# A change to a kernel

A Trainium2 kernel in Tile. Each change is traced through the code before it is run; then its result is given, and at the end why.

## The inputs

From the reference program:

~~~python
kernel_name = 'mk_conv_seq_d1_conv_nchw384_a830e4'
def setup_inputs(seed: int = 0):
    np.random.seed(seed)
    _w = jnp.asarray
    def _rec_inputs():
        import jax
        import jax.numpy as jnp
        _gk = jax.random.key(seed)
        x = -0.0005058 + 1 * jax.random.normal(jax.random.fold_in(_gk, 1), (4, 384, 48, 48), jnp.float32)
        return x
    x = _rec_inputs()
    def _L0_conv_setup():
        import jax, jax.numpy as jnp
        import numpy as np
        from jax import lax
        DIM = 384
        NUM_HEADS = 8
        HEAD_DIM = DIM // NUM_HEADS
        KS = 7
        LN_EPS = 1e-06
        BN_EPS = 1e-05
        def _layernorm(t, g, b):
            mu = jnp.mean(t, axis=-1, keepdims=True)
            var = jnp.mean(jnp.square(t - mu), axis=-1, keepdims=True)
            return (t - mu) * lax.rsqrt(var + LN_EPS) * g + b
        key = jax.random.key(seed)
        ks = jax.random.split(key, 8)
        B, C, H, W = (4, DIM, 48, 48)
        x = jax.random.normal(ks[0], (B, C, H, W), dtype=jnp.float32)
        conv_w = jax.random.normal(ks[1], (C, 1, KS, KS), dtype=jnp.float32) * (1.0 / KS)
        bn_gamma = jnp.ones((C,), jnp.float32)
        bn_beta = jnp.zeros((C,), jnp.float32)
        bn_mean = jnp.zeros((C,), jnp.float32)
        bn_var = jnp.ones((C,), jnp.float32)
        ln_gamma = jnp.ones((C,), jnp.float32)
        ln_beta = jnp.zeros((C,), jnp.float32)
        qkv_w = jax.random.normal(ks[2], (3 * C, C), dtype=jnp.float32) * C ** (-0.5)
        qkv_b = jnp.zeros((3 * C,), jnp.float32)
        proj_w = jax.random.normal(ks[3], (C, C), dtype=jnp.float32) * C ** (-0.5)
        proj_b = jnp.zeros((C,), jnp.float32)
        return dict(x=x, conv_w=conv_w, bn_gamma=bn_gamma, bn_beta=bn_beta, bn_mean=bn_mean, bn_var=bn_var, ln_gamma=ln_gamma, ln_beta=ln_beta, qkv_w=qkv_w, qkv_b=qkv_b, proj_w=proj_w, proj_b=proj_b)
    _L0_conv_all = _L0_conv_setup()
    _L0_conv_in = {k: v for k, v in _L0_conv_all.items() if k in ('conv_w', 'bn_gamma', 'bn_beta', 'bn_mean', 'bn_var', 'ln_gamma', 'ln_beta', 'qkv_w', 'qkv_b', 'proj_w', 'proj_b', )}
    del _L0_conv_all
    return {
        "x": x,
        "L0_conv_conv_w": _L0_conv_in["conv_w"],
        "L0_conv_bn_gamma": _L0_conv_in["bn_gamma"],
        "L0_conv_bn_beta": _L0_conv_in["bn_beta"],
        "L0_conv_bn_mean": _L0_conv_in["bn_mean"],
        "L0_conv_bn_var": _L0_conv_in["bn_var"],
        "L0_conv_ln_gamma": _L0_conv_in["ln_gamma"],
        "L0_conv_ln_beta": _L0_conv_in["ln_beta"],
        "L0_conv_qkv_w": _L0_conv_in["qkv_w"],
        "L0_conv_qkv_b": _L0_conv_in["qkv_b"],
        "L0_conv_proj_w": _L0_conv_in["proj_w"],
        "L0_conv_proj_b": _L0_conv_in["proj_b"],
    }
~~~

## The kernel

This version passes the check below. Parts that the changes do not touch are left out, as marked.

~~~python
from collections import deque
from contextlib import ExitStack
from itertools import chain, cycle
import concourse.bass as bass
import concourse.tile as tile
from concourse import mybir
from concourse.masks import make_identity
from concourse._compat import with_exitstack
F32 = mybir.dt.float32
AF = mybir.ActivationFunctionType
ALU = mybir.AluOpType
AX = mybir.AxisListType
P = 128
NH = 8
HD = 48
KS = 7
LN_EPS = 1e-6
BN_EPS = 1e-5
SAFE = 1e15
RG = 8
BATCH = 6
# ... lines 22 to 28 stand in the diff
    tails = a[288:384].rearrange("(h c r) f -> h r c f", h=2, c=3)
    return [(0, heads[0]), (48, tails[0]), (64, heads[1]), (112, tails[1])]
@with_exitstack
def unshifted_pass(
    ctx: ExitStack,
    tc: tile.TileContext,
    x: bass.AP,
    conv_w: bass.AP,
    bn: bass.AP,
    ln: bass.AP,
    ln_pair: bass.AP,
    qk_b: bass.AP,
    v_b: bass.AP,
    qkv_wT: bass.AP,
    proj_wT: bass.AP,
    proj_b: bass.AP,
    out: bass.AP,
    inside: bass.AP,
    judge,
):
    nc = tc.nc
    B, C, N = x.shape
    W = 48
    H = N // W
    CC = C // P
    G = RG * W
    NG = N // G
    NB = G // P
    NP = NH // 2
    KB = N // P
    SCALE = float(HD) ** -0.5
    HA = HD + 1
    NT = B * NG
    PAD = KS // 2
    const = ctx.enter_context(tc.tile_pool(name="const", bufs=1))
# ... lines 64 to 78 stand in the diff
        for p0, piece in segments(src):
            by = tails if tails and p0 % 64 else queue
            by.dma_start(out=dst[p0 : p0 + piece.shape[0]], in_=piece)
    xn = {}
    def load_x(b, g):
        t = big.tile([P, CC, G], F32, tag=f"xn{g}", name=f"xn{b}_{g}")
        load_packed(t, x[b, :, g * G : (g + 1) * G])
        xn[b, g] = t
    slabs = {}
    def load_slab(b, g, tails=None):
        first, end = max(0, g * RG - PAD), min(H, (g + 1) * RG + PAD)
        t = work.tile([P, CC, (RG + 2 * PAD) * W], F32, tag="slab", name=f"slab{b}_{g}")
        load_packed(t[:, :, 0 : (end - first) * W], x[b, :, first * W : end * W], tails=tails)
        slabs[b, g] = (t, first, end)
    loads = ExitStack()
    loads.enter_context(
# ... lines 95 to 98 left out
    natural = const.tile([P, CC, T0 + 3], F32, tag="natural", name="natural")
    norms = const.tile([P, 6, CC], F32, tag="norms", name="norms")
    vec = const.tile([P, CC, T0 + 3], F32, tag="vec", name="vec")
    cw, shift, gain, beta = vec[:, :, 0:T0], vec[:, :, T0], vec[:, :, T0 + 1], vec[:, :, T0 + 2]
    inv = const.tile([P, CC], F32, tag="inv", name="inv")
    neg_half = const.tile([P, CC], F32, tag="neg_half", name="neg_half")
    qk_vec = const.tile([P, 2, CC], F32, tag="qk_vec", name="qk_vec")
    vbp = const.tile([P, CC, 1], F32, tag="vbp", name="vbp")
    pb = const.tile([P, CC], F32, tag="pb", name="pb")
    ident = const.tile([P, P], F32, tag="ident", name="ident")
    mean_w = const.tile([P, P], F32, tag="mean_w", name="mean_w")
    eps = const.tile([P, 1], F32, tag="eps", name="eps")
    nc.gpsimd.memset(neg_half, -0.5)
    make_identity(nc, ident)
    nc.gpsimd.memset(mean_w, 1.0 / C)
# ... lines 114 to 116 left out
    taps_in = big.tile([P, CC, T0], F32, tag="kt0", name="taps_in")
    nc.scalar.dma_start(out=taps_in, in_=conv_w)
    load_slab(0, 0)
    load_x(0, 0)
    nc.gpsimd.tensor_scalar_add(inv, norms[:, 3], BN_EPS)
    nc.gpsimd.tensor_tensor(inv, inv, neg_half, ALU.pow)
    nc.vector.tensor_copy(natural[:, :, T0 + 1 :], norms[:, 4:6].rearrange("p v c -> p c v"))
    nc.vector.tensor_mul(inv, inv, norms[:, 0])
    nc.vector.tensor_mul(natural[:, :, T0], norms[:, 2], inv)
    nc.vector.tensor_sub(natural[:, :, T0], norms[:, 1], natural[:, :, T0])
    for c in range(CC):
        nc.vector.tensor_scalar(
            natural[:, c, 0:T0], taps_in[:, c], inv[:, c : c + 1], None, ALU.mult
        )
    queues = cycle((nc.gpsimd, nc.scalar, nc.gpsimd))
    for c in range(CC):
        for r, n, first in ((0, HD, 0), (64, HD, 1), (48, 16, 6), (112, 16, 7)):
            head = first + 2 * c if first < 6 else first
            ch = head * HD + (16 * c if first >= 6 else 0)
            while n:
                part = min(n, P - ch % P)
                next(queues).dma_start(
                    out=vec[r : r + part, c, :],
                    in_=natural[ch % P : ch % P + part, ch // P, :],
                )
                r, n, ch = r + part, n - part, ch + part
    w_qk = const.tile([P, CC, 2, CC, P], F32, tag="w_qk", name="w_qk")
# ... lines 144 to 150 stand in the diff
    ]
    load_packed(w_v, qkv_wT[:, 2 * C :])
    load_packed(staged[1], qkv_wT[:, C : 2 * C])
    load_packed(staged[0], qkv_wT[:, 0:C])
    load_x(0, 1)
    for g in range(2, NG):
        load_x(0, g)
    with nc.allow_non_contiguous_dma(reason="a few vectors, once"):
        for j in range(2):
# ... lines 160 to 166 left out
    nc.gpsimd.dma_start(out=pb, in_=proj_b)
    load_packed(w_o, proj_wT)
# ... lines 169 to 171 left out
    def window(slab, a, g, first, end, c, tap):
        dy, dx = tap // KS - PAD, tap % KS - PAD
        r0, r1 = max(g * RG, -dy), min((g + 1) * RG, H - dy)
        c0, c1 = max(0, -dx), min(W, W - dx)
        if r0 >= r1:
            return None
        img = slab[:, c, : (end - first) * W].rearrange("p (h w) -> p h w", w=W)
        a = a.rearrange("p (h w) -> p h w", w=W)
        return (
            img[:, r0 + dy - first : r1 + dy - first, c0 + dx : c1 + dx],
            a[:, r0 - g * RG : r1 - g * RG, c0:c1],
        )
    def conv_ops(t):
        b, g = divmod(t, NG)
        if t + 1 < NT:
            load_slab(*divmod(t + 1, NG))
        slab, first, end = slabs[b, g]
        acc = work.tile([P, CC, G], F32, tag="acc", name=f"acc{t}", bufs=3)
# ... lines 190 to 192 left out
        for i, tap in enumerate(taps):
            for c in range(CC) if t or i >= PE_TAPS else range(1, CC):
                part = window(slab, acc[:, c, :], g, first, end, c, tap)
                if not part:
                    continue
                src, dst = part
                weight = cw[:, c, tap : tap + 1]
                if tap == taps[0]:
                    nc.vector.tensor_scalar(
                        dst, src, weight, shift[:, c : c + 1], ALU.mult, ALU.add
                    )
                else:
                    nc.vector.scalar_tensor_tensor(dst, src, weight, dst, ALU.mult, ALU.add)
                yield
    def diagonal(i):
        return diagonals[i // 6].rearrange("p i f -> p (i f)")[:, i % 6 * P : i % 6 * P + P]
# ... lines 209 to 220 stand in the diff
    def norm_slots(t):
        return (6, 9) if t else (8, 10)
# ... lines 223 to 237 stand in the diff
            time -= {(5, 1): 2.3, (6, 1): 2.2, (7, 1): 2.3, (9, 0): 0.4, (10, 0): 4.5}.get(
                (s, half), 0.0
            )
        return max(0.3, time)
    def spare_at_keys(g, h):
        time = 4.6 - {0: 0.6, 4: 1.2}.get(h, 0.0)
        if g < NG - X_LATER:
            time -= {0: 2.3, 2: 2.2, 4: 2.3}.get(h, 0.0)
        if 0 < g <= NG - X_LATER:
            time -= {1: 0.4, 3: 2.6}.get(h, 0.0)
        return time - {(1, 1): 2.7, (2, 1): 1.4}.get((g, h), 0.0)
    points, room = [], []
    for t in range(NT):
# ... lines 251 to 253 left out
        points += [("slot", t, s, h) for s in range(NSLOT) for h in range(2)]
        room += [spare(t, s, h) for s in range(NSLOT) for h in range(2)]
    each = CC * KS * KS
    due = [
        (points.index(("slot", t - 1, norm_slots(t - 1)[0], 0)), t * each) for t in range(1, NT)
    ]
    share = {}
    def plan(done):
        done = float(done)
        given = round(done)
        for i, point in enumerate(points):
            ahead = [(sum(room[i:end]), n - done) for end, n in due if end > i]
            rate = max((n / time for time, n in ahead[: 2 * NG]), default=0.0)
# ... lines 267 to 269 left out
    def convolve(*point):
        for _ in range(share[point]):
            next(stream)
    few = G // 32
    def spread(s):
        return s.rearrange("p (k i) -> p k i", i=1).to_broadcast([P, few, 32])
    class Norm:
        def __init__(self, src):
            self.src = src
# ... lines 279 to 284 stand in the diff
        def sum(self):
            self.add(self.src)
# ... lines 287 to 296 stand in the diff
        def root(self):
            y, u = self.buf[:, 1, :], self.buf[:, 2, :]
            nc.scalar.activation(u, self.m, AF.Ln, bias=eps)
            nc.scalar.activation(y, u, AF.Exp, scale=-0.5)
            nc.scalar.activation(u, y, AF.Square)
        def newton(self):
            y, u = self.buf[:, 1, :], self.buf[:, 2, :]
            nc.vector.scalar_tensor_tensor(u, self.m, eps, u, ALU.add, ALU.mult)
            nc.vector.scalar_tensor_tensor(u, u, -1.0, y, ALU.add, ALU.mult)
            nc.vector.scalar_tensor_tensor(y, u, -0.5, y, ALU.mult, ALU.add)
            return over_chunks(y)
        def out(self):
            part = work.tile([P, few], F32, tag="part", name="part")
            parts = dram.tile([32, 4, few], F32, tag="parts", name="parts")
            self.four = work.tile([P, 4 * few], F32, tag="four", name="four")
            nc.vector.transpose(self.buf[:, 1, :], self.buf[:, 0, :])
            nc.vector.tensor_reduce(
                part, self.buf[:, 1, :].rearrange("p (k i) -> p k i", i=32), AX.X, ALU.add
            )
            nc.sync.dma_start(out=parts.rearrange("i q k -> q i k"), in_=part)
            nc.sync.dma_start(
                out=self.four,
                in_=parts.rearrange("i q k -> i (q k)")
                .rearrange("(o i) f -> o i f", o=1)
                .to_broadcast([4, 32, 4 * few]),
            )
        def few_in(self):
            self.v = work.tile([P, few], F32, tag="few", name="few")
            nc.vector.tensor_reduce(
                self.v, self.four.rearrange("p (q k) -> p k q", k=few), AX.X, ALU.add
            )
        def few_centre(self):
            self.few_in()
            m = self.buf[:, 2, :]
            nc.vector.transpose(m, spread(self.v))
            nc.vector.scalar_tensor_tensor(
                self.src, over_chunks(m), -1.0 / C, self.src, ALU.mult, ALU.add
            )
        def few_variance(self):
            self.few_in()
            nc.vector.tensor_scalar(self.v, self.v, 1.0 / C, LN_EPS, ALU.mult, ALU.add)
        def few_root(self):
            self.y = work.tile([P, few], F32, tag="few_y", name="few_y")
            self.u = work.tile([P, few], F32, tag="few_u", name="few_u")
            nc.scalar.activation(self.u, self.v, AF.Ln)
            nc.scalar.activation(self.y, self.u, AF.Exp, scale=-0.5)
            nc.scalar.activation(self.u, self.y, AF.Square)
        def few_newton(self):
            u, y = self.u, self.y
            nc.vector.tensor_mul(u, u, self.v)
            nc.vector.scalar_tensor_tensor(u, u, -1.0, y, ALU.add, ALU.mult)
            nc.vector.scalar_tensor_tensor(y, u, -0.5, y, ALU.mult, ALU.add)
            nc.vector.transpose(self.buf[:, 2, :], spread(y))
            return over_chunks(self.buf[:, 2, :])
        def scale(self, rs):
            nc.vector.tensor_mul(self.src, self.src, rs)
    def project(dst, weights, src, n=G):
        for c in range(CC):
            nc.tensor.matmul(dst, lhsT=weights(c), rhs=src(c), start=c == 0, stop=c == CC - 1)
    def gather_tails(dst, src):
        for c in range(CC):
            for r in (0, 64):
                nc.sync.dma_start(
                    out=dst[r + 16 * c : r + 16 * c + 16], in_=src[r + HD : r + 64, c, :]
                )
    keys, values = {}, {}
    def from_x(b, g, before=None, ao=None):
        src = xn[b, g]
        k = big.tile([P, CC, G], F32, tag=f"k{g}", name=f"k{b}_{g}")
        k3 = big.tile([P, G], F32, tag=f"kt{g}", name=f"kt{b}_{g}")
        v = big.tile([P, NB, NH, HA], F32, tag=f"v{g}", name=f"v{b}_{g}")
        keys[b, g], values[b, g] = (k, k3), v
        nc.gpsimd.memset(v[:, :, :, HD:HA], 1.0)
        queries_of_group = []
        def value(blk, r):
            project(
                r[:, :C],
                lambda c: src[:, c, blk * P : (blk + 1) * P],
                lambda c: w_v[:, c, :],
            )
            yield
            nc.scalar.copy(v[:, blk, :, 0:HD], r[:, :C].rearrange("p (h d) -> p h d", d=HD))
            yield
        def key(u, r):
            project(r[:, :G], lambda c: w_qk[:, c, 1, u, :], lambda c: src[:, c, :])
            yield
# ... lines 383 to 385 left out
            if u == CC - 1:
                gather_tails(k3, k)
            yield
        def query(u, r):
            project(r[:, :G], lambda c: w_qk[:, c, 0, u, :], lambda c: src[:, c, :])
            queries_of_group.append(r)
            yield
            if u == CC - 1:
                for i, q in enumerate(queries_of_group):
                    nc.scalar.activation(
                        src[:, i, :], q[:, :G], AF.Identity, bias=qkb[:, 0, i : i + 1]
                    )
            yield
        def output(co, r):
            project(r[:, :G], lambda c: w_o[:, c, co * P : (co + 1) * P], lambda c: ao[:, c, :])
            yield
            finish(before, co, r[:, :G])
            yield
        todo = [(value, i) for i in range(NB)] + [(key, i) for i in range(CC)]
        todo += [(query, i) for i in range(CC)]
# ... lines 406 to 412 stand in the diff
                next(step)
            yield
# ... lines 415 to 423 stand in the diff
                lambda c: staged[i][:, c, :] if i < 2 else w_v[:, c, :],
            )
    def rows_out(some):
        row = work.tile([P, C, CC], F32, tag="rb", name="row", bufs=1)
        row = row.rearrange("p c n -> p (c n)")[0:1, 0 : C * len(some)]
        row = row.rearrange("o (c n) -> o c n", n=len(some))
        for j, i in enumerate(some):
            nc.scalar.copy(row[:, :, j], rows[i])
        bias = dram.tile([C, len(some)], F32, tag=f"bias{some[0]}", name="bias", bufs=1)
        columns = const.tile(
            [P, CC, len(some)], F32, tag=f"columns{some[0]}", name=f"columns{some[0]}"
        )
        nc.scalar.dma_start(out=bias.rearrange("(o c) i -> o c i", o=1), in_=row)
        with nc.allow_non_contiguous_dma(reason="a few vectors, once"):
# ... lines 438 to 444 left out
        tails = staged[i][:, c, 288:384].rearrange("p (h u r) -> p h u r", h=2, r=16)
        for h in range(2):
            w = w_qk[:, c, i, :, 64 * h : 64 * h + 64]
            nc.scalar.mul(w[:, :, 0:HD], heads[:, :, h, :], gain[:, c : c + 1])
            nc.scalar.mul(w[:, :, HD:64], tails[:, h, :, :], gain[:, c : c + 1])
    def key_bias(columns):
        nc.vector.tensor_add(qkb[:, 1, :], qk_vec[:, 1, :], columns[:, :, 0])
        nc.vector.tensor_add(vbp, vbp, columns[:, :, 1:2])
    def query_bias(columns):
# ... lines 454 to 467 stand in the diff
        nc.vector.tensor_mul(acc, acc, rs)
    def query_end(t):
        acc = accs.pop(t)
        q = xn[divmod(t, NG)]
        q3 = work.tile([P, G], F32, tag="qt", name=f"qt{t}")
        queries[t] = q, q3
        for c in range(CC):
            nc.vector.scalar_tensor_tensor(
# ... lines 476 to 488 stand in the diff
            den = dram.tile([NH, G], F32, tag="den", name=f"den{t}")
# ... lines 490 to 546 stand in the diff
        residuals[t] = xr
    held = {}
    def hold(t):
# ... lines 550 to 563 stand in the diff
        nc.vector.scalar_tensor_tensor(
            xr[:, co, :], m, pb[:, co : co + 1], xr[:, co, :], ALU.add, ALU.add
        )
# ... lines 567 to 608 stand in the diff
        nonlocal n_first
        n_first += n
        for _ in range(n):
# ... lines 612 to 618 stand in the diff
    norm = Norm(xn[0, 0])
    norm.mean_of(norm.src)
    first_products(1)
    shift_rows((2, 1))
    convolve_first(4)
    norm.centre()
    norm.squares()
    columns = rows_out((1, 2))
    convolve_first(4)
    norm.mean_of(norm.buf)
    norm.root()
# ... lines 630 to 634 left out
    norm.scale(norm.newton())
    for c in range(CC):
        scale_rows(1, c)
    for g in range(NG):
        last = g == NG - 1
        making = from_x(0, g)
        next(making)
        if g == 0:
            scale_rows(0, 0)
        convolve_first(10 if last else 4)
        if g == 0:
            add_products()
        norm = Norm(accs[0] if last else xn[0, g + 1])
        norm.sum()
        if g == 0:
            key_bias(columns)
        if last:
            next(making)
        norm.mean()
        convolve_first(3)
        norm.centre()
        norm.squares()
        next(making)
# ... lines 658 to 661 left out
        norm.sum_squares()
        norm.mean()
        norm.root()
        next(making)
        if g == 0:
            query_bias(columns_q)
        next(making)
        next(making, None)
        convolve_first(5 if last else 13)
        if last:
            local_end(0, norm.newton())
            query_end(0)
        else:
            norm.scale(norm.newton())
    plan(n_first - (each - PE_TAPS))
# ... lines 677 to 684 stand in the diff
                before = t - NG + gk
                load_residual(before)
                making = from_x(b, gk, before, ao if gk < NG - 1 else outputs[before][0])
                new = X_LATER + gk if X_LATER + gk < NG else None
                old = norms_x.get(gk - 1)
                next(making)
                convolve("kv", t, gk, 0)
                if new is not None:
                    norms_x[gk] = Norm(xn[b, new])
                    norms_x[gk].sum()
                    norms_x[gk].out()
                next(making)
# ... lines 697 to 699 left out
                if gk == 1:
                    query_end(t)
                    rb = divide(t - 1)
                if gk == 2:
                    last_ao = outputs[t - 1][0]
                    nc.vector.tensor_mul(last_ao, last_ao, rb)
                convolve("kv", t, gk, 1)
                next(making)
                convolve("kv", t, gk, 2)
                if new is not None:
                    norms_x[gk].few_centre()
                    norms_x[gk].squares()
                next(making)
                convolve("kv", t, gk, 3)
                if old:
                    old.scale(old.few_newton())
                next(making)
                convolve("kv", t, gk, 4)
                if new is not None:
                    norms_x[gk].sum_squares()
                    norms_x[gk].out()
                next(making)
                if gk < NG - 2:
                    ao = fetch(before + 1)
        following = t + 1 < NT
        next_image = b + 1 < B
# ... lines 726 to 756 stand in the diff
                local_end(t + 1, norm.few_newton() if t else norm.newton())
# ... lines 758 to 766 stand in the diff
                norm.few_variance()
            convolve("slot", t, s, 0)
# ... lines 769 to 779 stand in the diff
                norm.few_root() if t else norm.root()
            if s == first and t == 0:
                norm.centre()
            convolve("slot", t, s, 1)
            if coming and s == X_SLOTS[0]:
# ... lines 785 to 798 stand in the diff
                norm_x.out()
            if coming and s == X_SLOTS[0] + 1:
                norm_x.sum_squares()
                norm_x.out()
            if following and s == first - 1:
                norm = Norm(accs[t + 1])
                norm.sum()
                if t:
                    norm.out()
            if following and s == first + 1:
# ... lines 809 to 852 stand in the diff
    with tc.tile_pool(name="keep", bufs=1) as keep:
        inside = keep.tile([P, few], F32, tag="inside", name="inside")
        outside = keep.tile([P, few], F32, tag="outside", name="outside")
        ones = keep.tile([P, 1], F32, tag="ones_col", name="ones_col")
        total = keep.tile([1, 1], F32, tag="total", name="total")
        flag = keep.tile([1, 1], mybir.dt.int32, tag="flag", name="flag")
        counts = []
        nc.vector.memset(inside, 1.0)
        nc.vector.memset(ones, 1.0)
        def count(m):
            nc.vector.tensor_scalar(outside, inside, 0.5, None, ALU.is_lt)
            counts.append(m[0:1, :few])
            nc.tensor.matmul(counts[0], lhsT=ones, rhs=outside, start=True, stop=True)
        def decide():
            nc.vector.tensor_reduce(total, counts[0], AX.X, ALU.add)
            nc.vector.tensor_copy(flag, total)
        unshifted_pass(tc, *args, inside, (count, decide))
# ... lines 870 to 873 left out
def shifted_pass(
    ctx: ExitStack,
    tc: tile.TileContext,
    x: bass.AP,
    conv_w: bass.AP,
    bn: bass.AP,
    ln: bass.AP,
    ln_pair: bass.AP,
    qk_b: bass.AP,
    v_b: bass.AP,
    qkv_wT: bass.AP,
    proj_wT: bass.AP,
    proj_b: bass.AP,
    out: bass.AP,
):
    nc = tc.nc
    B, C, N = x.shape
    W = 48
    H = N // W
    CC = C // P
    G = RG * W
    NG = N // G
    NB = G // P
    NP = NH // 2
    KB = N // P
    SCALE = float(HD) ** -0.5
    HA = HD + 1
    KP = 64 + HA
    const = ctx.enter_context(tc.tile_pool(name="const", bufs=1))
    work = ctx.enter_context(tc.tile_pool(name="work", bufs=2))
    kv = ctx.enter_context(tc.tile_pool(name="kv", bufs=NG + 1))
    ps_s = ctx.enter_context(tc.tile_pool(name="ps_s", bufs=2, space=bass.MemoryType.PSUM))
    ps_o = ctx.enter_context(tc.tile_pool(name="ps_o", bufs=1, space=bass.MemoryType.PSUM))
    ps_m = ctx.enter_context(tc.tile_pool(name="ps_m", bufs=3, space=bass.MemoryType.PSUM))
    def psum():
        return ps_m.tile([P, 512], F32, tag="m", name="pm")
    x_tiles = {}
    def load_x(b):
        t = const.tile([P, CC, N], F32, tag="x", name=f"x{b}")
        for c in range(CC):
            nc.sync.dma_start(out=t[:, c, :], in_=x[b, c * P : (c + 1) * P, :])
        x_tiles[b] = t
    load_x(0)
    ident = const.tile([P, P], F32, tag="ident", name="ident")
# ... lines 918 to 927 left out
    pb = load("pb", proj_b, [P, CC])
# ... lines 929 to 943 left out
    w_o = const.tile([P, CC, C], F32, tag="w_o", name="w_o")
    nc.gpsimd.memset(w_qk, 0.0)
    for c in range(CC):
        rows = qkv_wT[c * P : (c + 1) * P, :]
# ... lines 948 to 954 left out
    inv = const.tile([P, CC], F32, tag="inv", name="inv")
    shift = const.tile([P, CC], F32, tag="shift", name="shift")
# ... lines 957 to 968 left out
        for blk in range(NB):
# ... lines 970 to 974 left out
        for blk in range(NB):
# ... lines 976 to 982 left out
        for blk in range(NB):
# ... lines 984 to 992 left out
    def x_normalized(b, g):
        xs = x_tiles[b]
        kept = {}
        def dst(xt, blk):
# ... lines 997 to 1002 left out
        for c in range(CC):
# ... lines 1004 to 1008 left out
            nc.scalar.activation(
# ... lines 1010 to 1013 left out
                scale=ln_sb[:, 0, c : c + 1],
# ... lines 1015 to 1028 left out
    keys, values = {}, {}
# ... lines 1030 to 1037 left out
        for blk in range(NB):
# ... lines 1039 to 1053 left out
        keys[b, g], values[b, g] = k, v
    taps = sorted(range(KS * KS), key=lambda t: t != KS * KS // 2)
    queries, residuals = {}, {}
    def q_part(b, g):
        xs = x_tiles[b]
        xr = work.tile([P, CC, G], F32, tag="xr", name=f"xr{b}_{g}")
# ... lines 1060 to 1062 left out
        for c in range(CC):
            img = xs[:, c, :].rearrange("p (h w) -> p h w", w=W)
            a = acc[:, c, :].rearrange("p (h w) -> p h w", w=W)
            for t in taps:
# ... lines 1067 to 1071 left out
                src = img[:, r0 + dy : r1 + dy, c0 + dx : c1 + dx]
                dst = a[:, r0 - g * RG : r1 - g * RG, c0:c1]
# ... lines 1074 to 1107 left out
    def max_part(b, g, p):
        q = queries[b, g][p]
        part = work.tile([P, 2 * NB, NG], F32, tag="part", name="part")
        for blk in range(NB):
# ... lines 1112 to 1126 left out
        nc.vector.tensor_reduce(neg, part, AX.X, ALU.max, negate=True)
# ... lines 1128 to 1138 left out
    outputs = {}
    def pair_output(b, g, p, osb):
        if p == 0:
            outputs[b, g] = work.tile([P, NB, NH, HD], F32, tag="ao", name="ao", bufs=1)
        ao = outputs[b, g]
        tp = psum()
        ot = tp[:, :G].rearrange("p (t h d) -> p t h d", t=NB, h=2)
        for blk in range(NB):
# ... lines 1147 to 1151 left out
        rden = work.tile([P, NB, 2, 1], F32, tag="rden", name="rden")
# ... lines 1153 to 1159 left out
    def group_output(b, g):
        ao = outputs.pop((b, g))
        xr = residuals.pop((b, g))
# ... lines 1163 to 1173 left out
        for co in range(CC):
# ... lines 1175 to 1192 left out
        for _ in range(n):
# ... lines 1194 to 1201 left out
    def finish():
        while behind:
            advance(1)
    def attention(b, g, p, ahead, units):
# ... lines 1206 to 1209 left out
        def weigh(kb, pt):
            for j in range(2):
                r = 64 * j
                nc.tensor.matmul(
                    o[r : r + HA, :G],
                    lhsT=values[b, kb // NB][:, kb % NB, 2 * p + j, :],
                    rhs=pt[:, j, :],
                    start=kb == 0,
                    stop=kb == KB - 1,
                )
        last = None
        for kb in range(KB):
            s = ps_s.tile([P, 2, 512], F32, tag="s", name="s")
            blk = kb % NB
# ... lines 1224 to 1232 left out
            pt = work.tile([P, 2, G], F32, tag="pt", name="pt", bufs=3)
# ... lines 1234 to 1238 left out
            last = (kb, pt)
# ... lines 1240 to 1254 left out
        for _ in max_part(b, 0, 0):
# ... lines 1256 to 1278 left out
def kernel(**inputs):
# ... lines 1280 to 1283 left out
    B, C, H, W = x.shape
# ... lines 1285 to 1306 left out
    for name, a in laid.items():
        a = np.ascontiguousarray(a)
        arrays[f"in_{name}_dram"] = a
        args.append(
            nc.dram_tensor(
# ... lines 1312 to 1314 left out
    args.append(nc.dram_tensor("out_0_dram", (B, C, H * W), F32, kind="ExternalOutput").ap())
# ... lines 1316 to 1319 left out
~~~

## The check

Each version is built for the chip and then run in the instruction-level simulator with its race detector on. The run must end, and the outputs must be finite and agree with the reference within bounds. A version can fail by a data race, a semaphore race, a deadlock, NaN or inf, wrong values, a read of memory that it has not written, or a refusal by the build. The simulator fills memory that was never written with NaN and refuses most reads of bytes that still belong to an earlier tile. Tile gives a tile its slot at its first write; tiles of one tag take their slots in the order in which the code first writes them, while other ready work may be reordered; a deadlock over slots is found when the kernel is built.

## Change 1, to the kernel above

~~~diff
--- before.py
+++ after.py
@@ -22,7 +22,8 @@
 NSLOT = 12
 X_SLOTS = 4, 7
 X_LATER = 3
-OUT_SLOTS = 5, 8, 10
+OUT_SLOT = 4
+LAG = 2
 PE_TAPS = 10
 def segments(a: bass.AP):
     heads = a[0:288].rearrange("(c h d) f -> h d c f", c=3, h=2)
@@ -64,15 +65,17 @@
     big = ctx.enter_context(tc.tile_pool(name="big", bufs=1))
     work = ctx.enter_context(tc.tile_pool(name="work", bufs=2))
     dram = ctx.enter_context(tc.tile_pool(name="dram", bufs=2, space=bass.MemoryType.DRAM))
-    ps_r = ctx.enter_context(tc.tile_pool(name="ps_r", bufs=3, space=bass.MemoryType.PSUM))
-    ps_o = ctx.enter_context(tc.tile_pool(name="ps_o", bufs=1, space=bass.MemoryType.PSUM))
-    ps_m = ctx.enter_context(tc.tile_pool(name="ps_m", bufs=1, space=bass.MemoryType.PSUM))
+    ps_r = ctx.enter_context(tc.tile_pool(name="ps_r", bufs=2, space=bass.MemoryType.PSUM))
+    ps_o = ctx.enter_context(tc.tile_pool(name="ps_o", bufs=2, space=bass.MemoryType.PSUM))
     engines = {mybir.EngineType.PE, mybir.EngineType.DVE, mybir.EngineType.Activation}
     ctx.enter_context(tc.manual_schedule(engines=engines))
     def ring():
         return ps_r.tile([P, 2, 512], F32, tag="r", name="r")
-    def bank():
-        return ps_m.tile([P, 512], F32, tag="m", name="m")
+    def accumulator():
+        return ps_o.tile([P, 2, 512], F32, tag="o", name="o")
+    either = cycle((accumulator, ring))
+    def two_banks():
+        return next(either)()
     def over_chunks(a):
         return a.rearrange("p (o g) -> p o g", o=1).to_broadcast([P, CC, G])
     def load_packed(dst, src, queue=nc.sync, tails=None):
@@ -144,7 +147,7 @@
     w_v = const.tile([P, CC, C], F32, tag="w_v", name="w_v")
     w_o = const.tile([P, CC, C], F32, tag="w_o", name="w_o")
     diagonals = [
-        work.tile([P, 2, C], F32, tag="pt", name="pt", bufs=9) for _ in range(-(-PE_TAPS // 6))
+        work.tile([P, 2, C], F32, tag="pt", name="pt", bufs=5) for _ in range(-(-PE_TAPS // 6))
     ]
     staged = [
         big.tile([P, CC, C], F32, tag=f"k{NG - 1 - i}", name=f"staged{i}") for i in range(2)
@@ -209,12 +212,13 @@
     def make_diagonals():
         for i, tap in enumerate(taps[:PE_TAPS]):
             nc.scalar.mul(diagonal(i), ident, cw[:, 0, tap : tap + 1])
+    first_sum = accumulator()[:, 0, :G]
     coming_products = deque(enumerate(taps[:PE_TAPS]))
     def first_products(n):
         slab, first, end = slabs[0, 0]
         for _ in range(n):
             i, tap = coming_products.popleft()
-            src, part = window(slab, sums[:, :G], 0, first, end, 0, tap)
+            src, part = window(slab, first_sum, 0, first, end, 0, tap)
             nc.tensor.matmul(
                 part, lhsT=diagonal(i), rhs=src, start=i == 0, stop=i == PE_TAPS - 1
             )
@@ -223,15 +227,13 @@
     def spare(t, s, half):
         b, g = divmod(t, NG)
         first, second = norm_slots(t)
-        time = 4.0
+        time = 3.8 - (0.7 if s % 3 == 0 and half else 0.0)
         if b + 1 < B and g >= X_LATER:
             time -= {(3, 1): 2.3, (4, 1): 2.2, (5, 1): 2.3, (7, 0): 0.4, (8, 0): 2.6}.get(
                 (s, half), 0.0
             )
         if g:
             time -= {(2, 0): 0.7, (4, 1): 1.4}.get((s, half), 0.0)
-            if b == B - 1 and s in OUT_SLOTS:
-                time += -0.6 if half else 2.1
         if t == 0:
             time -= {(7, 1): 1.1, (8, 1): 1.4, (9, 1): 1.1, (11, 0): 5.0}.get((s, half), 0.0)
         elif t + 1 < NT:
@@ -279,6 +281,11 @@
             self.buf = work.tile([P, CC, G], F32, tag="sq", name="sq")
         def squares(self):
             nc.scalar.activation(self.buf, self.src, AF.Square)
+        def square_jobs(self):
+            for c in range(CC):
+                yield lambda c=c: nc.scalar.activation(
+                    self.buf[:, c, :], self.src[:, c, :], AF.Square
+                )
         def add(self, src):
             nc.vector.tensor_add(self.buf[:, 0, :], src[:, 0, :], src[:, 1, :])
             nc.vector.tensor_add(self.buf[:, 0, :], self.buf[:, 0, :], src[:, 2, :])
@@ -287,10 +294,15 @@
         def sum_squares(self):
             self.add(self.buf)
         def mean(self):
-            self.m = bank()[:, :G]
+            self.m = two_banks()[:, 0, :G]
             nc.tensor.matmul(self.m, lhsT=mean_w, rhs=self.buf[:, 0, :], start=True, stop=True)
+        def mean_kept(self):
+            m = ring()[:, 0, :G]
+            nc.tensor.matmul(m, lhsT=mean_w, rhs=self.buf[:, 0, :], start=True, stop=True)
+            self.m = self.buf[:, 0, :]
+            nc.scalar.copy(self.m, m)
         def mean_of(self, src):
-            self.m = bank()[:, :G]
+            self.m = two_banks()[:, 0, :G]
             project(self.m, lambda c: mean_w, lambda c: src[:, c, :])
         def centre(self):
             nc.vector.tensor_sub(self.src, self.src, over_chunks(self.m))
@@ -406,7 +418,7 @@
         if ao is not None:
             todo += [(output, i) for i in range(CC)]
         while todo:
-            r = ring()
+            r = two_banks()
             steps = [f(i, r[:, j, :]) for j, (f, i) in enumerate(todo[:2])]
             todo = todo[2:]
             for step in steps + steps:
@@ -415,9 +427,9 @@
     qkb = const.tile([P, 2, CC], F32, tag="qkb", name="qkb")
     rows = [None] * CC
     def shift_rows(some):
-        r = ring() if len(some) > 1 else None
+        r = two_banks()
         for j, i in enumerate(some):
-            rows[i] = bank()[0:1, :C] if r is None else r[0:1, j, :C]
+            rows[i] = r[0:1, j, :C]
             project(
                 rows[i],
                 lambda c: beta[:, c : c + 1],
@@ -454,14 +466,16 @@
         nc.vector.tensor_add(qkb[:, 0, :], qk_vec[:, 0, :], columns[:, :, 0])
         nc.vector.tensor_add(qkb[:, 0, :], qkb[:, 0, :], beta)
     def output_bias():
-        m = bank()
+        m = ring()[:, 0, 0:CC]
         for co in range(CC):
             project(
                 m[:, co : co + 1],
                 lambda c: w_o[:, c, co * P : (co + 1) * P],
                 lambda c: vbp[:, c, :],
             )
-        nc.vector.tensor_add(pb, pb, m[:, 0:CC])
+        added = const.tile([P, CC], F32, tag="inv", name="added")
+        nc.scalar.copy(added, m)
+        nc.vector.tensor_add(pb, pb, added)
     queries = {}
     def local_end(t, rs):
         acc = accs[t]
@@ -476,13 +490,12 @@
                 q[:, c, :], acc[:, c, :], gain[:, c : c + 1], q[:, c, :], ALU.mult, ALU.add
             )
         gather_tails(q3, q)
-    sums = ps_o.tile([P, 512], F32, tag="o", name="o")
     outputs = {}
     ended = []
-    def pair_end():
+    def pair_out():
         if not ended:
             return
-        t, p = ended.pop()
+        t, p, sums = ended[0]
         if p == 0:
             ao = work.tile([P, CC, G], F32, tag="ao", name=f"ao{t}")
             ao3 = work.tile([P, G], F32, tag="aot", name=f"aot{t}", bufs=1)
@@ -490,57 +503,46 @@
             outputs[t] = ao, ao3, den
         ao, ao3, den = outputs[t]
         dst = ao[:, p, :] if p < CC else ao3
-        final = t == NT - 1
-        if final and p == 0:
-            nc.gpsimd.memset(ao, 0.0)
-            nc.gpsimd.memset(ao3, 0.0)
+        nc.scalar.copy(dst[0 : 64 + HA], sums[0 : 64 + HA, 0, :G])
+    def pair_add():
+        if not ended:
+            return
+        t, p, sums = ended.pop()
+        ao, ao3, den = outputs[t]
+        dst = (ao[:, p, :] if p < CC else ao3)[0 : 64 + HA]
+        nc.vector.tensor_add(dst, sums[0 : 64 + HA, 1, :G], dst)
         for j in range(2):
             r = 64 * j
-            if final and j:
-                nc.vector.tensor_copy(dst[r : r + HA], sums[r : r + HA, :G])
-            else:
-                nc.scalar.copy(dst[r : r + HA], sums[r : r + HA, :G])
             nc.sync.dma_start(out=den[2 * p + j : 2 * p + j + 1], in_=dst[r + HD : r + HA])
-        if p == NP - 1 and not final:
+        if p == NP - 1:
             for c in range(CC):
                 for r in (0, 64):
                     nc.sync.dma_start(
                         out=ao[r + HD : r + 64, c, :], in_=ao3[r + 16 * c : r + 16 * c + 16]
                     )
-    def reciprocals(t, h0, h1):
+    def divide(t):
         few = NH * G // P
-        n = (h1 - h0) * G // few
-        rd = work.tile([P, few], F32, tag="rd", name="rd")[0:n]
-        nc.sync.dma_start(
-            out=rd, in_=outputs[t][2][h0:h1].rearrange("h (k f) -> (h k) f", f=few)
-        )
+        rd = work.tile([P, few], F32, tag="rd", name="rd")
+        rb = work.tile([P, CC, G], F32, tag="rb", name="rb", bufs=1)
+        rden = dram.tile([NH, G], F32, tag="rden", name=f"rden{t}")
+        nc.sync.dma_start(out=rd, in_=outputs[t][2].rearrange("h (k f) -> (h k) f", f=few))
         nc.vector.reciprocal(rd, rd)
         for bound, op in ((SAFE, ALU.is_le), (1 / SAFE, ALU.is_ge)):
-            nc.vector.scalar_tensor_tensor(inside[0:n], rd, bound, inside[0:n], op, ALU.mult)
-        return rd
-    def divide(t, n=NH):
-        rb = work.tile([P, CC, G], F32, tag="rb", name="rb", bufs=1)
-        rden = dram.tile([NH, G], F32, tag="rden", name=f"rden{t}")
-        if n < NH:
-            nc.gpsimd.memset(rb, 0.0)
-        rd = reciprocals(t, 0, n)
-        nc.sync.dma_start(
-            out=rden[0:n].rearrange("h (k f) -> (h k) f", f=NH * G // P), in_=rd
-        )
+            nc.vector.scalar_tensor_tensor(inside, rd, bound, inside, op, ALU.mult)
+        nc.sync.dma_start(out=rden.rearrange("h (k f) -> (h k) f", f=few), in_=rd)
         heads = rden[0:6].rearrange("(c h) n -> h c n", h=2)
         for j in range(2):
             r = 64 * j
+            last = rden[6 + j : 7 + j].rearrange("o (x n) -> o x n", x=1)
             nc.sync.dma_start(
                 out=rb[r : r + HD], in_=heads[j : j + 1].to_broadcast([HD, CC, G])
             )
-            if n == NH:
-                last = rden[6 + j : 7 + j].rearrange("o (x n) -> o x n", x=1)
-                nc.sync.dma_start(out=rb[r + HD : r + 64], in_=last.to_broadcast([16, CC, G]))
+            nc.sync.dma_start(out=rb[r + HD : r + 64], in_=last.to_broadcast([16, CC, G]))
         return rb
     residuals = {}
     def load_residual(t):
         b, g = divmod(t, NG)
-        xr = work.tile([P, CC, G], F32, tag="xr", name=f"xr{t}", bufs=1)
+        xr = work.tile([P, CC, G], F32, tag="xr", name=f"xr{t}")
         nc.sync.dma_start(
             out=xr, in_=x[b, :, g * G : (g + 1) * G].rearrange("(c p) n -> p c n", p=P)
         )
@@ -550,14 +552,9 @@
         held[t] = dram.tile([P, CC, G], F32, tag=f"held{t % NG}", name=f"held{t}", bufs=1)
         nc.sync.dma_start(out=held[t], in_=outputs[t][0])
     def fetch(t):
-        ao = work.tile([P, CC, G], F32, tag="af", name=f"af{t}", bufs=1)
+        ao = work.tile([P, CC, G], F32, tag="af", name=f"af{t}")
         nc.sync.dma_start(out=ao, in_=held[t])
         return ao
-    def output_step(t, co):
-        ao = outputs[t][0]
-        m = bank()
-        project(m[:, :G], lambda c: w_o[:, c, co * P : (co + 1) * P], lambda c: ao[:, c, :])
-        finish(t, co, m[:, :G])
     def finish(t, co, m):
         b, g = divmod(t, NG)
         xr = residuals[t]
@@ -567,42 +564,60 @@
         nc.sync.dma_start(
             out=out[b, co * P : (co + 1) * P, g * G : (g + 1) * G], in_=xr[:, co, :]
         )
-    weighing = []
-    def scores(t, s):
-        b = t // NG
-        p, k0 = s // (KB // BATCH), s % (KB // BATCH) * BATCH
+    halves = [slice(64 * i, 64 * i + 64) for i in range(2)]
+    jobs = deque()
+    weighing = deque()
+    sums = None
+    def score(t, p, kb):
         q, q3 = queries[t]
-        batch = []
-        for kb in range(k0, k0 + BATCH):
-            k, k3 = keys[b, kb // NB]
-            blk = kb % NB
-            r = ring()
-            for j in range(2):
-                rows = slice(64 * j, 64 * j + HD)
-                kk, qq = (k[rows, p, :], q[rows, p, :]) if p < CC else (k3[rows], q3[rows])
+        k, k3 = keys[t // NG, kb // NB]
+        blk = kb % NB
+        r = ring()
+        for j in range(2):
+            rows = slice(64 * j, 64 * j + HD)
+            kk, qq = (k[rows, p, :], q[rows, p, :]) if p < CC else (k3[rows], q3[rows])
+            for h in halves:
                 nc.tensor.matmul(
-                    r[:, j, :G], lhsT=kk[:, blk * P : (blk + 1) * P], rhs=qq, start=True, stop=True
+                    r[h, j, :G],
+                    lhsT=kk[:, blk * P + h.start : blk * P + h.stop],
+                    rhs=qq,
+                    start=True,
+                    stop=True,
                 )
-            pt = work.tile([P, 2, G], F32, tag="pt", name="pt", bufs=9)
-            nc.scalar.activation(pt, r[:, :, :G], AF.Exp, scale=SCALE)
-            batch.append((kb, pt))
-            if kb == k0 + BATCH // 2 - 1:
-                pair_end()
-        weighing.append((t, p, batch))
+        pt = work.tile([P, 2, G], F32, tag="pt", name="pt", bufs=5)
+        nc.scalar.activation(pt, r[:, :, :G], AF.Exp, scale=SCALE)
+        weighing.append((t, p, kb, pt))
+        if jobs:
+            jobs.popleft()()
     def weigh():
-        t, p, batch = weighing.pop(0)
-        for kb, pt in batch:
+        nonlocal sums
+        t, p, kb, pt = weighing.popleft()
+        if kb == 0:
+            sums = accumulator()
+        for i, h in enumerate(halves):
             for j in range(2):
                 r = 64 * j
                 nc.tensor.matmul(
-                    sums[r : r + HA, :G],
-                    lhsT=values[t // NG, kb // NB][:, kb % NB, 2 * p + j, :],
-                    rhs=pt[:, j, :],
+                    sums[r : r + HA, i, :G],
+                    lhsT=values[t // NG, kb // NB][h, kb % NB, 2 * p + j, :],
+                    rhs=pt[h, j, :],
                     start=kb == 0,
                     stop=kb == KB - 1,
                 )
-        if batch[-1][0] == KB - 1:
-            ended.append((t, p))
+        if kb == KB - 1:
+            ended.append((t, p, sums))
+    def attend(t, s, half):
+        p, k0 = s // (KB // BATCH), s % (KB // BATCH) * BATCH
+        n = BATCH // 2
+        for kb in range(k0 + n * half, k0 + n * half + n):
+            score(t, p, kb)
+            if len(weighing) > LAG:
+                weigh()
+    def rest():
+        while weighing:
+            weigh()
+        while jobs:
+            jobs.popleft()()
     stream = chain(*(conv_ops(t) for t in range(NT)))
     n_first = 0
     def convolve_first(n):
@@ -612,7 +627,7 @@
             next(stream)
     def add_products():
         a = accs[0][:, 0, :]
-        nc.vector.scalar_tensor_tensor(a, sums[:, :G], shift[:, 0:1], a, ALU.add, ALU.add)
+        nc.vector.scalar_tensor_tensor(a, first_sum, shift[:, 0:1], a, ALU.add, ALU.add)
     make_diagonals()
     first_products(3)
     convolve_first(2)
@@ -677,8 +692,9 @@
     for t in range(NT):
         b, g = divmod(t, NG)
         if g == 0 and b:
-            weigh()
-            pair_end()
+            rest()
+            pair_out()
+            pair_add()
             load_x(b, NG - 1)
             norms_x = {}
             for gk in range(NG):
@@ -726,31 +742,20 @@
         coming = next_image and g >= X_LATER
         first, second = norm_slots(t)
         for s in range(NSLOT):
-            scores(t, s)
+            attend(t, s, 0)
+            if s % (KB // BATCH) == 0:
+                pair_out()
             if s == 2 and g:
                 rb = divide(t - 1)
-            if s == 0 and g and not next_image:
-                load_residual(t - 1)
             if s == 0 and coming:
                 load_x(b + 1, g - X_LATER)
-            if s == 0 and not following:
-                ending = big.tile([P, CC, G], F32, tag="xn0", name="ending")
-                nc.gpsimd.memset(ending[:, 0, :], 0.0)
-                for j in range(2):
-                    r = 64 * j
-                    nc.sync.dma_start(
-                        out=ending[r : r + HD, 0, :], in_=proj_wT[(6 + j) * HD : (7 + j) * HD]
-                    )
-                    nc.gpsimd.tensor_copy(
-                        ending[:, 1, r : r + 64], ident[:, r + HD : r + HA].to_broadcast([P, 64])
-                    )
-            if s == NSLOT - 1 and not following:
-                load_residual(t)
-                rb = divide(t, 6)
-            if s == NSLOT - 4 and next_image and g == NG - 1:
+            if s == NSLOT - 4 and g == NG - 1:
                 ao = fetch(t - g)
-                for later in range(X_LATER, NG - 1):
-                    load_x(b + 1, later)
+                if next_image:
+                    for later in range(X_LATER, NG - 1):
+                        load_x(b + 1, later)
+                else:
+                    load_residual(t - g)
             if coming and s == X_SLOTS[1] + 1:
                 norm_x.scale(norm_x.few_newton())
             if following and s == second + 1:
@@ -758,9 +763,9 @@
                 if g < NG - 1:
                     query_end(t + 1)
             if coming and s == X_SLOTS[0] + 1:
-                norm_x.squares()
+                jobs.extend(norm_x.square_jobs())
             if following and s == first + 1:
-                norm.squares()
+                jobs.extend(norm.square_jobs())
             if coming and s == X_SLOTS[1]:
                 norm_x.few_variance()
             if t and following and s == second:
@@ -769,11 +774,10 @@
             if t == 0 and s == CC:
                 output_bias()
             if t == 0 and s in (first, second):
-                norm.mean()
-            if s in OUT_SLOTS and g and not next_image:
-                output_step(t - 1, OUT_SLOTS.index(s))
-            if weighing[0][0] != t or s:
-                weigh()
+                norm.mean_kept()
+            attend(t, s, 1)
+            if s % (KB // BATCH) == 0:
+                pair_add()
             if coming and s == X_SLOTS[1]:
                 norm_x.few_root()
             if following and s == second:
@@ -785,14 +789,10 @@
                 norm_x.few_centre()
             if t and following and s == first:
                 norm.few_centre()
-            if s == OUT_SLOTS[0] - 1 and g:
+            if s == OUT_SLOT and g:
                 ao = outputs[t - 1][0]
                 nc.vector.tensor_mul(ao, ao, rb)
-                if next_image:
-                    hold(t - 1)
-            if s == NSLOT - 1 and not following:
-                ao = outputs[t][0]
-                nc.vector.tensor_mul(ao, ao, rb)
+                hold(t - 1)
             if coming and s == X_SLOTS[0] - 1:
                 norm_x = Norm(xn[b + 1, g - X_LATER])
                 norm_x.sum()
@@ -809,44 +809,30 @@
                 norm.sum_squares()
                 if t:
                     norm.out()
-    weigh()
-    pair_end()
-    ao, ao3, _ = outputs[NT - 1]
-    r, r2 = ring(), ring()
-    parts = r[:, 0, :G], r[:, 1, :G], r2[:, 0, :G]
-    def first_six(co):
-        for c in range(CC):
-            nc.tensor.matmul(
-                parts[co],
-                lhsT=w_o[:, c, co * P : (co + 1) * P],
-                rhs=ao[:, c, :],
-                start=c == 0,
-                stop=False,
-            )
-    def last_two(co):
-        nc.tensor.matmul(
-            parts[co],
-            lhsT=ending[:, 0, co * P : (co + 1) * P],
-            rhs=ao3,
-            start=False,
-            stop=True,
-        )
-    first_six(0)
-    m = bank()
-    nc.tensor.matmul(m[:, :G], lhsT=ending[:, 1, 0:P], rhs=ao3, start=True, stop=True)
-    first_six(1)
-    first_six(2)
-    nc.vector.reciprocal(ending[:, 2, :], m[:, :G])
-    nc.vector.tensor_mul(ao3, ao3, ending[:, 2, :])
-    reciprocals(NT - 1, 6, NH)
-    last_two(0)
-    judge[0](bank())
-    last_two(1)
-    last_two(2)
-    finish(NT - 1, 0, parts[0])
-    judge[1]()
-    finish(NT - 1, 1, parts[1])
-    finish(NT - 1, 2, parts[2])
+    rest()
+    pair_out()
+    pair_add()
+    for before in range(NT - NG, NT):
+        last = before == NT - 1
+        if last:
+            ao = outputs[before][0]
+            nc.vector.tensor_mul(ao, ao, rb)
+        else:
+            load_residual(before + 1)
+        for co in range(CC):
+            if co % 2 == 0:
+                r = two_banks()
+            m = r[:, co % 2, :G]
+            project(m, lambda c: w_o[:, c, co * P : (co + 1) * P], lambda c: ao[:, c, :])
+            finish(before, co, m)
+        if before + 2 < NT:
+            ao = fetch(before + 1)
+        if before == NT - NG:
+            rb = divide(NT - 1)
+        if before == NT - NG + 1:
+            judge[0](two_banks()[:, 0, :])
+        if before == NT - NG + 2:
+            judge[1]()
 def conv_attention(tc: tile.TileContext, *args):
     nc = tc.nc
     few = NH * RG * 48 // P
~~~

### Trace

1. The hunks in order.
- Constants: `OUT_SLOTS` becomes `OUT_SLOT = 4` and `LAG = 2`.
- Pools: `ps_r` goes 3 to 2 bufs and `ps_o` 1 to 2. `ps_m` and `bank()` go, and `accumulator`, `either` and `two_banks` arrive.
- `diagonals`: tag `pt` goes from 9 to 5 bufs.
- `first_sum` replaces `sums` for the first taps.
- `spare` changes planning numbers only.
- `Norm`: `square_jobs` and `mean_kept` are new, and the means use `two_banks`.
- `from_x` and `shift_rows` use `two_banks`. `output_bias` goes through `ring` and an SBUF tile `added` under tag `inv`.
- `pair_end` splits into `pair_out` (ACT, bank 0, rows 0:113) and `pair_add` (DVE, bank 1, rows 0:113).
- `divide` is always full. Tags `xr` and `af` go to 2 bufs, and `output_step` goes.
- `score`, `weigh`, `attend` and `rest` replace the batch scheme, with 64-row halves.
- The main loop and the tail are rewritten, and the last image is projected at the end.

2. PSUM space. A `[P, 2, 512]` F32 tile is 4096 bytes, or two banks. Two `r` plus two `o` make 8 banks, exactly the 16 KiB. SBUF: `pt` gives back 4 x 3072 = 12288 bytes, while `xr` and `af` add 2 x 4608 = 9216. The net is 3072 bytes less, so no sum is needed.

3. Can the prologue deadlock, with `first_sum` holding one `o` slot until `add_products`? The first `norm.mean_of` takes the other `o` slot, and `norm.centre()` reads it before the second `mean_of` asks again. The latter is read last by `norm.newton()`, before the group loop. With slots taken from free ones, `first_sum` blocks nobody, because DVE never needs the next `o` tile in order to release the last.
For group 0 the `two_banks` calls are v0v1, mean, v2k0, mean, k1k2, q0q1, q2. The second mean (held until `newton`) and q0q1 (held until the q2 step) fall in the same pool under either parity, and two slots hold them. For the last group the calls are v0v1, v2k0, mean, k1k2, mean, q0q1, q2, and the second mean shares a pool with q2, again two. In the kv phase there are six pairs and no mean, with at most q0q1 and q2 open in different pools. This closes.

4. `mean_kept`: the matmul reads `buf[:, 0, :]`, then ACT writes the same bytes after waiting for the matmul through `m`. At t=0, s=8, `centre` reads them, and the squares overwrite `buf` at s=9. At s=10 `root` writes `buf[:, 1]` and `buf[:, 2]` only, so `self.m` in chunk 0 survives until `newton` at s=11. Closed.

5. Are the square jobs all run before `sum_squares`? `jobs.extend` comes before `attend(t, s, 1)`, which has `n = 3` scores and pops one job each. There are three jobs, at s=5 for `norm_x` and at s=7 (9 at t=0) for `norm`, so the two sets never meet. `sum_squares` follows in the same slot. Each lambda binds `c=c`. Closed.

6. `output_bias`: three one-column groups are complete one after another in one bank, so a later start clears only the bits of finished groups. `added` reuses the 12-byte `inv`, whose last reads are in the setup. Closed.

7. `score`: head j contracts over rows 64j to 64j+47 and writes bank j. Both column halves `r[0:64]` and `r[64:128]` are written, so the Exp of `r[:, :, :G]` reads only written rows. Row tiles 0 and 64 go to different banks, as the Trainium skill's page "PSUM — Partial Sum Buffer" requires of different row tiles that write at the same time.

8. `weigh`: half i reads key rows 64i onward and writes bank i, again one row tile per bank. `start=kb == 0` for r=0 clears quadrants 0 and 1, and for r=64 quadrants 2 and 3, so neither clears the other. Live `pt` tiles: after a score there are three in `weighing`, then `weigh` removes one, so five slots suffice.
Pair boundary: after kb=17 of pair 0 is scored, kb=16 and 17 are still waiting. At slot 3, scores 0, 1 and 2 trigger `weigh` for 16, 17 and the new 0. `ended` is set at 17, then kb=0 takes the second `o` slot. `pair_out` and `pair_add` follow in the same slot, so the old tile is free long before pair 2. No deadlock.

9. Which rows of `sums` are written? The only writers are
`sums[r : r + HA, i, :G]` with r = 0 and 64 and `HA = 49`. `lhsT` is `[h, kb % NB, 2 * p + j, :]`, 49 columns wide. Written partitions are therefore 0..48 and 64..112. Partitions 49..63 are not.
The new reader is
`nc.scalar.copy(dst[0 : 64 + HA], sums[0 : 64 + HA, 0, :G])`, partitions 0..112, which includes 49..63. The removed code copied `sums[r : r + HA, :G]` for each j and never touched that gap.

10. Could something else fill 49..63 of this tile? The weighing matmuls have no padding column, and no memset touches `sums`. The Trainium skill, on the PSUM page, says that on the inactive partitions of a written quadrant the bit is set and the data is left untouched, so the rounding to 32 writes no data there. No writer exists under the name `sums`.

11. What do those bytes hold? Both `o` slots come from one tag. The prologue's `two_banks` tiles wrote all 128 partitions of their `o` slots (`project(r[:, :G], ...)` with 128 columns). `first_sum` wrote all partitions of bank 0 of its own slot. When `sums` takes a slot at kb=0, rows 49..63 still carry an earlier tile's values, or were never written. Either is what the simulator refuses, or fills with NaN.

12. Is the gap harmless numerically? In `ao`, rows 48..63 are later overwritten by the tail DMAs, and in `ao3` only rows r..r+48 are used. The values would therefore not reach the output. That does not remove the read itself, which happens on ACT at t=0, s=3. `pair_add` repeats it on bank 1: `sums[0 : 64 + HA, 1, :G]`. The in-place `dst` operand there was at least written by `pair_out`.

13. The rest, briefly. `divide(t - 1)` at s=2 follows `pair_add` at s=0, which completes the tails. `hold` at s=4 precedes the next use of the `ao` slot but one. In the tail, `fetch(18)` and `load_residual(18)` are issued at t=23, s=8. Residuals 19..23 and fetches 19..22 follow in turn, and `rb` for tile 23 is made at 18 and used at 23. `count` comes after that last `divide`, and its PSUM tile shares its pool with only one other live tile before `judge[1]()`. All close.

14. Weighing. Slots, banks, flags and job order close on the printed lines. The one open item is certain on every schedule: the merged copy over partitions 0..112 reads 15 partitions that no instruction of that tile writes, first at pair 0 of t=0. Later overwriting makes wrong output unlikely, but the check refuses stale or unwritten reads. The forecast is a refused read of PSUM bytes at the first `pair_out`.

Verdict before the run: it reads memory that it has not written, or goes out of bounds (chance of passing: 14 in 100).

### Result

The version read memory that it had not written, or went out of bounds.

~~~text
RuntimeError: Attempt to read data for psum tensor o_914 (id: 51) accessed memory that's potentially conflicting with
  - o_835 (line 75, id: 44)
~~~

## Trying a fix

Steps 9 and 11 found this fault: `o_914` is likely the first pair's `sums`, and `o_835` the earlier tile whose bytes still fill partitions 49..63 of that slot. The reads must follow the two written ranges, in `pair_out` and, per step 12, in `pair_add`.

~~~diff
--- before.py
+++ after.py
@@ -504,5 +504,7 @@
         ao, ao3, den = outputs[t]
         dst = ao[:, p, :] if p < CC else ao3
-        nc.scalar.copy(dst[0 : 64 + HA], sums[0 : 64 + HA, 0, :G])
+        for j in range(2):
+            r = 64 * j
+            nc.scalar.copy(dst[r : r + HA], sums[r : r + HA, 0, :G])
     def pair_add():
         if not ended:
@@ -510,8 +512,8 @@
         t, p, sums = ended.pop()
         ao, ao3, den = outputs[t]
-        dst = (ao[:, p, :] if p < CC else ao3)[0 : 64 + HA]
-        nc.vector.tensor_add(dst, sums[0 : 64 + HA, 1, :G], dst)
+        dst = ao[:, p, :] if p < CC else ao3
         for j in range(2):
             r = 64 * j
+            nc.vector.tensor_add(dst[r : r + HA], sums[r : r + HA, 1, :G], dst[r : r + HA])
             nc.sync.dma_start(out=den[2 * p + j : 2 * p + j + 1], in_=dst[r + HD : r + HA])
         if p == NP - 1:
~~~

Each read now covers partitions 0..48 or 64..112, exactly what `weigh` writes in both banks. The skipped rows of `ao` are filled by the tail DMAs before the multiplication by `rb`, and those of `ao3` are never read. No tile or slot is added; each pair gains one ACT and one DVE instruction. The remaining risk is a later fault, such as a race or a wrong value in the rewritten tail, that the refused read hid. Chance of passing: 80 in 100.

The patched version passed the check.

The patched version passed in the simulator; it was not run on a chip. The patch cures the refused read: both readers take only the written rows. The two hunks passed together, so neither was tested alone. Given up are the single ACT copy and the single DVE add over both heads; the two-bank sums and the 64-row halves stay. The printed code shows no other reader of the gap.

## Why change 1 failed

A read of a tile should cover only bytes that some instruction has written for that tile; here only the matmuls write `sums`, and the simulator refuses bytes that still belong to an earlier tile. Before the change the per-head copies had the same row range as the matmuls.

On a chip the stale values would land in rows 49..63 of `ao`, which the tail DMAs replace before projection, or in unused rows of `ao3`; by the code only the checker objects.

The trace in hindsight. Steps 9 to 11 decided it, and they hold. The result settles the doubt left in step 11 between stale and never-written bytes: the bytes belonged to an earlier tile. Step 12's claim that the gap does not reach the output agrees with the code. Step 3 counts PSUM tiles through a prologue and group loop with left-out lines, so that count is not fully shown, and step 14 goes too far in saying that the slots close on the printed lines; the failing build did reach simulation, and the patched version ran to its end, so no slot deadlock arose.

To carry over. When reads of a tile are merged into one partition range, compare that range with the partitions that the tile's own instructions write: here, with 49 rows at bases 0 and 64, partitions 49..63 have no writer.
